# A change to a kernel

A Trainium2 kernel in raw Bass. Each change is traced through the code before it is run; then its result is given, and at the end why.

## The inputs

The reference program's inputs, by name, type and shape:

~~~text
x: float32 [2, 1024, 256]
ctx_1024: float32 [2, 64, 256]
mask_BxS2_if1: int32 [2, 64]
mask_BxS2_ik1: int32 [2, 64]
L0_attn_Wq: float32 [256, 256]
L0_attn_Wk: float32 [256, 64]
L0_attn_Wv: float32 [256, 64]
L0_attn_Wo: float32 [256, 256]
L0_xattn_Wq: float32 [256, 256]
L0_xattn_bq: float32 [256]
L0_xattn_Wk: float32 [256, 256]
L0_xattn_bk: float32 [256]
L0_xattn_Wv: float32 [256, 256]
L0_xattn_bv: float32 [256]
L0_xattn_Wo: float32 [256, 256]
L0_xattn_bo: float32 [256]
L0_ffn_gate_w: float32 [256, 8]
L0_ffn_bias: float32 [8]
L0_ffn_up_w: float32 [8, 256, 1024]
L0_ffn_up_b: float32 [8, 1024]
L0_ffn_down_w: float32 [8, 1024, 256]
L0_ffn_down_b: float32 [8, 256]
L0_ffn_sw_up: float32 [256, 1024]
L0_ffn_sb_up: float32 [1024]
L0_ffn_sw_down: float32 [1024, 256]
L0_ffn_sb_down: float32 [256]
L1_attn_time_mix_k: float32 [256]
L1_attn_time_mix_v: float32 [256]
L1_attn_time_mix_r: float32 [256]
L1_attn_time_decay: float32 [256]
L1_attn_time_first: float32 [256]
L1_attn_Wk: float32 [256, 256]
L1_attn_Wv: float32 [256, 256]
L1_attn_Wr: float32 [256, 256]
L1_attn_Wo: float32 [256, 256]
L1_attn_ln_w: float32 [256]
L1_attn_ln_b: float32 [256]
L1_xattn_Wq_w: float32 [256, 256]
L1_xattn_Wq_b: float32 [256]
L1_xattn_Wk_w: float32 [256, 256]
L1_xattn_Wk_b: float32 [256]
L1_ffn_w_gate: float32 [16, 256]
L1_ffn_w1_e: float32 [16, 128, 256]
L1_ffn_w3_e: float32 [16, 128, 256]
L1_ffn_w2_e: float32 [16, 256, 128]
L1_ffn_w1_s: float32 [256, 256]
L1_ffn_w3_s: float32 [256, 256]
L1_ffn_w2_s: float32 [256, 256]
~~~

## The kernel

This version passes the check below. Parts that the changes do not touch are left out, as marked.

~~~python
from contextlib import ExitStack
import numpy as np
import concourse.bass as bass
from concourse import mybir
F32 = mybir.dt.float32
BF16 = mybir.dt.bfloat16
I32 = mybir.dt.int32
ALU = mybir.AluOpType
ACT = mybir.ActivationFunctionType
AX_X = mybir.AxisListType.X
ds = bass.ds
P = 128
B, S, D = 2, 1024, 256
T = B * S
NT = T // P
TB = S // P
KD = D // P
NH, KVH, HD = 16, 4, 16
# ... lines 19 to 22 left out
def bcast(ap, dim, n):
    shape = list(ap.shape)
    shape.insert(dim, n)
    return ap.unsqueeze(dim).to_broadcast(shape)
# ... lines 27 to 29 left out
    def sb(self, name, shape, dt=F32):
        return self.stack.enter_context(self.nc.sbuf_tensor(f"{self.name}_{name}", shape, dt))
    def ps(self, name, shape, dt=F32):
        return self.stack.enter_context(self.nc.psum_tensor(f"{self.name}_{name}", shape, dt))
    def sem(self, name):
        s = self.stack.enter_context(self.nc.semaphore(f"{self.name}_{name}"))
        self.sems.append(s.num)
        return s
# ... lines 38 to 56 left out
class Chain:
    def __init__(self, eng, sem, passed=None):
        self.eng, self.sem, self.n, self.base, self.passed = eng, sem, 0, 0, passed
    def done(self, ins):
        ins.then_inc(self.sem, 1)
        self.n += 1
        return self.n
    def wait(self, n=None):
        self.eng.wait_ge(self.sem, self.base + (self.n if n is None else n))
        if self.passed is not None and not isinstance(self.base, int):
            settle(self.eng, self.passed)
    def link(self, ins):
        self.done(ins)
        self.wait()
    def enter(self, i, per):
        self.before, self.per = self.n, per
        self.base, self.n = self.n + i * per, 0
    def pause(self, tile):
        self.link(self.eng.memset(tile, 0.0))
    def leave(self, trips):
        assert self.n == self.per, (self.n, self.per)
        self.base, self.n = 0, self.before + self.per * trips
# ... lines 79 to 128 left out
    def __init__(self, plan, base, uses=TRANSPOSES + ("mx",)):
        self.plan, self.base, self.at, self.count = plan, base, [], [0] * len(base)
# ... lines 131 to 139 left out
        for (what, k), (bank, n) in zip(self.plan, self.at):
            yield what, k, bank, (self.base[bank] + n if bank is not None else None)
    def value(self, step):
        bank, n = self.at[self.plan.index(step)]
        return bank, self.base[bank] + n
    def after(self, times=1):
        return [b + times * c for b, c in zip(self.base, self.count)]
def looped(plan, i, banks, uses, before=None):
    placed = Placed(plan, [0] * banks, uses)
    placed.base = [b + i * c for b, c in zip(before or [0] * banks, placed.count)]
# ... lines 150 to 156 left out
def attention_stage(nc, a, G, y_sb, X):
    sc = Scope(nc, "att")
    sb, ps, sem = sc.sb, sc.ps, sc.sem
# ... lines 160 to 175 left out
    x_in, w_in, c_in = [pj.sem(f"x_in{n}") for n in range(3)], pj.sem("w_in"), pj.sem("c_in")
# ... lines 177 to 275 left out
    def build(eng, ch, i, p, ready, copies=True):
# ... lines 277 to 512 left out
class Cross0:
    SK = 64
    HH = NH // 2
    LOADS = 9
    def __init__(self, nc, up):
        self.sc = Scope(nc, "xw")
        sb = self.sc.sb
        lent = [up[:, e, :, :].rearrange("p k c -> p (k c)") for e in Globals.LENT]
        self.wx_f = lent[1].rearrange("p (n k c) -> p n k c", n=4, k=KD)
        self.wo = lent[0][:, 0:512].rearrange("p (k c) -> p k c", k=KD)
        self.spread = lent[0][:, 512:1536].rearrange("p (t k h d) -> p t k h d", t=XJ, k=KD, d=HD)
# ... lines 524 to 542 left out
        for to, name in ((self.wo, "Wo"), (self.wx_f, "WX"), (self.cT_f[:, :, :], "ctxT"), (self.mcol_i[:, :], "mask0c")):
# ... lines 544 to 549 left out
    def constants(self, pool):
        ch = Chain(pool, self.c_pool)
# ... lines 552 to 559 left out
        ch.link(pool.affine_select(out=self.bd[:, :], in_=self.bd[:, :], compare_op=ALU.is_ge, fill=0.0, base=0,
                                   pattern=[[-HD, self.HH]], channel_multiplier=1))
        ch.link(pool.affine_select(out=self.bd[:, :], in_=self.bd[:, :], compare_op=ALU.is_ge, fill=0.0, base=HD - 1,
                                   pattern=[[HD, self.HH]], channel_multiplier=-1))
        for u in range(2):
            part = self.ones2[self.SK * u:self.SK * u + self.SK, :, :, :]
            ch.link(pool.affine_select(out=part, in_=part, compare_op=ALU.not_equal, fill=1.0, base=-u,
                                       pattern=[[-2, XPAIRS], [0, 2], [1, NH]], channel_multiplier=0))
# ... lines 568 to 574 left out
        for b in range(B):
            ch.done(pool.affine_select(out=self.mask[:, b, 0, :], in_=self.mask[:, b, 0, :], compare_op=ALU.is_ge, fill=NEG,
                                       base=0, pattern=[[-1, self.SK]], channel_multiplier=1))
        for u in range(2):
            ch.done(pool.affine_select(out=self.cuts[:, u, :], in_=self.cuts[:, u, :], compare_op=ALU.is_ge, fill=NEG,
                                       base=self.SK * u, pattern=[[1, P]], channel_multiplier=-1))
# ... lines 581 to 584 left out
        for n in range(3):
            ch.link(pool.affine_select(out=self.sel[:, :, :, :], in_=self.sel[:, :, :, :], compare_op=ALU.not_equal, fill=1.0,
                                       base=-32 * n, pattern=[[-2, XPAIRS], [-1, 2], [0, self.SK]], channel_multiplier=1))
        for t in range(XJ):
            ch.done(pool.affine_select(out=self.spread[:, t, :, :, :], in_=self.spread[:, t, :, :, :],
                                       compare_op=ALU.not_equal, fill=1.0, base=-32 * t,
                                       pattern=[[-8, KD], [-1, 8], [0, HD]], channel_multiplier=1))
# ... lines 592 to 594 left out
XPAIRS = NH // 2
# ... lines 596 to 616 left out
        self.at, self.count, turn = {}, [0] * 8, {ring: 0 for ring in self.RINGS}
# ... lines 618 to 628 left out
def xattn_stage(nc, a, G, y_sb, X):
    sc = Scope(nc, "xa")
    sb, ps, sem = sc.sb, sc.ps, sc.sem
    J, SK, HH, NG, NP = XJ, X.SK, X.HH, XGROUPS, XPAIRS
    W, NPT = J * P, 8
    kbias, mask, causal, bd, sel, ones2 = X.kbias, X.mask, X.causal, X.bd, X.sel, X.ones2
    spread, VB, half, parts, pool_set = X.spread, X.VB, X.half, X.parts, X.pool_set
# ... lines 636 to 659 left out
    rest = sb("rest", [P, J, NH])
# ... lines 661 to 667 left out
    R = ps("R", [P, 8, 512])
# ... lines 669 to 684 left out
        bank, n = at[step]
        eng.wait_ge(ready[bank], n)
    def drained(eng, step):
        bank, n = at[step]
        eng.wait_ge(free[bank], n)
    def acquire(eng, step):
        bank, n = at[step]
# ... lines 692 to 697 left out
    with nc.Block() as block:
# ... lines 699 to 817 left out
        def _(dve):
# ... lines 819 to 822 left out
            ch.wait()
# ... lines 824 to 830 left out
            def moments(n, g, h):
                p = g % 2
                s = [ch.done(dve.bn_stats(st[n][p][:, j, :], xr[n][p][:, j, :])) for j in (2 * h, 2 * h + 1)]
                for m, j in enumerate((2 * h, 2 * h + 1)):
                    ch.wait(s[m])
                    last = dve.bn_aggr(mv[n][p][:, j, :], st[n][p][:, j, :])
                last.then_inc(var_ready[n], 1)
            for what, g, k in PLAN:
# ... lines 839 to 857 left out
                if what == "wo":
# ... lines 859 to 862 left out
                    dve.tensor_tensor(xr[0][p][:, j, :], R[:, bank, :].rearrange("p (j c) -> p j c", j=2),
                                      G.x_sb[:, tiles(g, k), :], ALU.add).then_inc(free[bank], 1)
# ... lines 865 to 898 left out
        def _(pe):
            for what, g, k in PLAN:
# ... lines 901 to 945 left out
                if what == "s":
# ... lines 947 to 952 left out
                    kind = 0 if opens(g) and t == 0 else 1
# ... lines 954 to 1003 left out
class Mixture0:
    E, K, F = 8, 2, 1024
    FB = F // P
    ITEMS = T * K // P + E - 1
def moe0_stage(nc, a, G, W):
    M = Mixture0
    E, K, F, FB, N = M.E, M.K, M.F, M.FB, M.ITEMS
    J, NX = 4, 4
    CE = NT * E
    Xd, Yd = a["Xd0"], a["Yd0"]
    SH = E
    C = 2 * P
    EARLY, GROUPS = NT // 4, NT // 2
    STORES = [len(range(p, N, 2)) for p in range(2)]
    sc = Scope(nc, "f0")
    sb, ps, sem = sc.sb, sc.ps, sc.sem
# ... lines 1020 to 1026 left out
    late = W.up[:, 0:E, :, :].rearrange("p e k f -> p (e k f)")
    hs_of = lambda m, at: m[:, at:at + 4096].rearrange("p (g b c) -> p g b c", g=2, b=FB)
    hs_early, hs_late = hs_of(work, 0), hs_of(late, 8192)
    xin = work[:, 0:1024].rearrange("p (n c) -> p n c", n=NX)
# ... lines 1031 to 1033 left out
    yo = work[:, 3584:4096].rearrange("p (b c) -> p b c", b=2)
    ga = late[:, 0:8192].rearrange("p (t r c) -> p t r c", t=NT, r=K)
    second = late[:, 12288:14336].rearrange("p (t c) -> p t c", t=8)
# ... lines 1037 to 1039 left out
    sg = sb("sg", [P, CE])
    top = sb("top", [P, NT, 8])
    ix = sb("ix", [P, NT, 8], mybir.dt.uint32)
    ixf = sb("ixf", [P, NT, K])
    hot = sb("hot", [P, K, E, NT], BF16)
    eye_e = sb("eye_e", [P, E])
    upper, ones = sb("upper", [P, P], BF16), sb("ones", [P, P], BF16)
    keep = sb("keep", [P, E, NT], BF16)
    one_f = sb("one_f", [P, E])
    steps = sb("steps", [P, NT])
# ... lines 1050 to 1058 stand in the diff
    idf = sb("idf", [1, N])
    ids = sb("ids", [1, N], I32)
    st = sb("st", [P, J, 6])
    mv = sb("mv", [P, NT, 2])
    rstd = sb("rstd", [P, NT])
    half = sb("half", [P, J])
    peaks = sb("peaks", [P, J])
    rest = sb("rest", [P, 16])
# ... lines 1067 to 1080 stand in the diff
    tr_ready, gelu_done = sem("tr_ready"), sem("gelu_done")
    dn_ready, dn_done = sem("dn_ready"), sem("dn_done")
    var_ready, rstd_ready, c_dve, c_pool = sem("var_ready"), sem("rstd_ready"), sem("c_dve"), sem("c_pool")
    FOURS = (2, 3, 0, 1, 2, 3)
    PARTS0 = [(0, 4), (4, 4), (8, 2), (10, 2), (12, 2), (14, 2)]
    with nc.Block() as block:
        @block.sync
# ... lines 1088 to 1104 stand in the diff
            pool.memset(half[:, :], -0.5)
            pool.memset(ones[:, :], 1.0)
            pool.memset(one_f[:, :], 1.0)
            pool.memset(keep[:, :, :], 1.0)
            ch.link(pool.memset(upper[:, :], 1.0))
            ch.done(pool.memset(keep[:, :, 0:1], 0.0))
            pool.affine_select(out=upper[:, :], in_=upper[:, :], compare_op=ALU.is_gt, fill=0.0, base=0,
# ... lines 1112 to 1141 stand in the diff
            def copy_four(n):
                at = 512 * (FOURS[n] % 2)
                act.wait_ge(turned[0], n + 1)
                if n in (2, 3):
                    act.wait_ge(logits, n - 1)
                act.activation(xTf[:, 0, at:at + 512], bank[:, 2 * (n % 2), :], ACT.Copy).then_inc(copied[0], 1)
            def shared_gelu(g):
                hs = hs_early if g < EARLY else hs_late
                if g >= 2:
                    act.wait_ge(sh_y, g - 1)
                for m in range(FB):
                    act.wait_ge(sh_up, FB * g + m + 1)
                    act.activation(hs[:, g % 2, m, :], bank[:, m % 4, 0:C], ACT.Gelu, bias=ub[:, SH, m:m + 1]
                                   ).then_inc(sh_gelu, 1)
            def gelu(u):
# ... lines 1157 to 1163 stand in the diff
                    if m == 0 and u:
                        act.wait_ge(dn_ready, u)
                    last = act.activation(hT[:, m, :], bank[:, TB_ + m // 4, (m % 4) * P:(m % 4 + 1) * P], ACT.Gelu,
                                          bias=ub[:, ds(e, 1), m])
# ... lines 1168 to 1173 left out
            act.wait_ge(b_in, 32)
            for g in range(EARLY):
                shared_gelu(g)
            act.wait_ge(ids_ready, 1)
# ... lines 1178 to 1188 stand in the diff
            tt = dve.tensor_tensor
            flat = lambda m: m[:, :, :].rearrange("p e t -> p (e t)")
            def copy_four(n, kk, b):
                at = 512 * (FOURS[n] % 2)
# ... lines 1193 to 1196 left out
            def choose():
                dve.wait_ge(w_in, 32)
                dve.wait_ge(logits, 4)
                tt(sg[:, :].rearrange("p (t e) -> p t e", e=E), bank[:, LOGITS, 0:CE].rearrange("p (t e) -> p t e", e=E),
                   bcast(gb[:, :], 1, NT), ALU.add).then_inc(biased, 1)
# ... lines 1202 to 1204 left out
                for t in range(NT):
                    ch.done(dve.max(top[:, t, :], sg[:, E * t:E * (t + 1)]))
                ch.wait()
                for t in range(NT):
                    ch.done(dve.max_index(ix[:, t, :], top[:, t, :], sg[:, E * t:E * (t + 1)]))
                ch.wait()
# ... lines 1211 to 1213 left out
                last.then_inc(hot_ready, 1)
                best = top[:, :, 0:K]
                ch.link(dve.tensor_reduce(tot[:, :], best, AX_X, ALU.add))
                ch.link(dve.tensor_scalar(tot[:, :], tot[:, :], 1e-6, None, ALU.add))
                ch.link(dve.reciprocal(tot[:, :], tot[:, :]))
                ch.link(tt(wgt[:, :, :], best, bcast(tot[:, :], 2, K), ALU.mult))
            def locate():
                dve.wait_ge(sums_ready, 1)
                before, total = bank[:, SUMS, 0:CE], bank[:, SUMS, CE:2 * CE]
                ch.link(dve.tensor_tensor_scan(flat(incl), flat(keep), total, 0.0, ALU.mult, ALU.add))
                ch.done(tt(flat(place), flat(incl), total, ALU.subtract))
                over = sg[:, :].rearrange("p (e t) -> p e t", e=E)
                ch.link(tt(over, bcast(incl[:, :, NT - 1], 2, NT), bcast(steps[:, :], 1, E), ALU.is_gt))
                ch.done(tt(flat(place), flat(place), before, ALU.add))
                ch.link(dve.tensor_reduce(tiles[:, :], over, AX_X, ALU.add))
                ch.link(dve.tensor_tensor_scan(ends[:, :], one_f[:, :], tiles[:, :], 0.0, ALU.mult, ALU.add))
                ch.link(tt(starts[:, :], ends[:, :], tiles[:, :], ALU.subtract))
                ch.link(dve.tensor_scalar(starts[:, :], starts[:, :], float(P), None, ALU.mult))
                ch.link(tt(place[:, :, :], place[:, :, :], bcast(starts[:, :], 2, NT), ALU.add))
# ... lines 1233 to 1243 stand in the diff
                   bcast(db[:, SH, :], 1, 2), ALU.add).then_inc(sh_kept, 1)
            def take_x(u):
                dve.wait_ge(xt_ready, u + 1)
                dve.tensor_copy(xT[:, u % 2, :, :], bank[:, XB + u % 2, 0:D].rearrange("p (k c) -> p k c", k=KD)
# ... lines 1248 to 1252 left out
            def take_down(u):
                p = u % 2
                e = dve.value_load(ids[0:1, u:u + 1], min_val=0, max_val=E - 1)
                dve.wait_ge(dn_ready, u + 1)
                if u >= 2:
                    dve.wait_ge(stored[p], 16 * (u // 2))
# ... lines 1259 to 1265 stand in the diff
            def add_shared(g):
                dve.wait_ge(sh_y, g + 1)
                tt(acc(2 * g, 2), bank[:, YB + g % 2, :], acc(2 * g, 2), ALU.add).then_inc(sh_kept, 1)
                dve.wait_ge(sh_kept, g + 1)
            def settle_some(i):
                t0, n = PARTS0[i]
                four, peak = range(t0, t0 + n), peaks[:, 0:n]
                ch.link(dve.tensor_reduce(peak, acc(t0, n).rearrange("p (t c) -> p t c", t=n), AX_X, ALU.max,
# ... lines 1274 to 1277 left out
                for j, t in enumerate(four):
                    ch.done(dve.scalar_tensor_tensor(acc(t), acc(t), peak[:, j:j + 1], G.x_sb[:, t, :], ALU.mult, ALU.add))
                ch.wait()
                for j, t in enumerate(four):
                    ch.done(dve.bn_stats(st[:, j, :], acc(t)))
                ch.wait()
# ... lines 1284 to 1286 left out
            def norm(i):
                dve.wait_ge(rstd_ready, i + 1)
                for t in range(PARTS0[i][0], sum(PARTS0[i])):
                    ch.done(dve.tensor_scalar(G.x_sb[:, t, :], acc(t), mv[:, t, 0:1], rstd[:, t:t + 1],
                                              ALU.subtract, ALU.mult))
            dve.wait_ge(consts, 1)
            for n in range(4):
# ... lines 1294 to 1299 stand in the diff
            dve.wait_ge(sh_gelu, FB * EARLY)
            take_x(0)
            take_up(0)
            take_x(1)
            for u in range(1, N):
                take_up(u)
                if u + 1 < N:
# ... lines 1307 to 1311 left out
            take_down(N - 1)
            for t in range(NT):
# ... lines 1314 to 1327 left out
            ch.wait()
        @block.tensor
        def _(pe):
            def turn_four(n):
                early = n < 4
                for kk in range(KD):
                    if early and n >= 2:
                        pe.wait_ge(copied[kk], n - 1)
                    if n == 4:
                        pe.wait_ge(xt_done, N)
# ... lines 1338 to 1340 left out
                    for j in range(J):
                        mm = pe.transpose(bank[:, b, j * P:(j + 1) * P], G.x_sb[:, J * FOURS[n] + j, kk * P:(kk + 1) * P],
                                          G.ident_f[:, :])
                    mm.then_inc(turned[kk], 1)
            def score(n):
                for kk in range(KD):
                    pe.wait_ge(copied[kk], n + 1)
                for j in range(J):
                    t, at = J * FOURS[n] + j, 512 * (FOURS[n] % 2) + P * j
                    for kk in range(KD):
                        mm = pe.matmul(bank[:, LOGITS, E * t:E * (t + 1)], xTf[:, kk, at:at + P], wg[:, kk, :],
                                       start=(kk == 0), stop=(kk == KD - 1))
                mm.then_inc(logits, 1)
            def count():
                pe.wait_ge(hot_ready, 1)
                for m, c in ((upper, 0), (ones, CE)):
                    for r in range(K):
# ... lines 1358 to 1363 stand in the diff
                    if FB * g + m >= 4:
                        pe.wait_ge(sh_gelu, FB * g + m - 3)
                    for kk in range(KD):
# ... lines 1367 to 1369 left out
            def shared_down(g):
                hs = hs_early if g < EARLY else hs_late
# ... lines 1372 to 1378 left out
                mm.then_inc(sh_y, 1)
            def expert(u):
                return pe.value_load(ids[0:1, u:u + 1], min_val=0, max_val=E - 1)
            def turn_x(u):
                pe.wait_ge(x_in[u % NX], 16 * (u // NX + 1))
# ... lines 1384 to 1388 left out
                mm.then_inc(xt_ready, 1)
# ... lines 1390 to 1408 left out
            def down(u, e):
                pe.wait_ge(gelu_done, 2 * u + 2)
                if u >= 2:
                    pe.wait_ge(dn_done, u - 1)
# ... lines 1413 to 1416 left out
            pe.wait_ge(w_in, 32)
# ... lines 1418 to 1428 left out
            shared_up(0)
            count()
            shared_up(1)
# ... lines 1432 to 1437 stand in the diff
            shared_down(3)
            pe.wait_ge(sh_gelu, FB * EARLY)
            pe.wait_ge(sh_kept, EARLY)
            pe.wait_ge(G.down_in, G.DOWN_LOADS)
            pe.wait_ge(G.up_late, G.LATE_LOADS)
            pe.wait_ge(ids_ready, 1)
# ... lines 1444 to 1447 left out
            for u in range(1, N):
# ... lines 1449 to 1451 left out
                if u + 1 < N:
# ... lines 1453 to 1459 left out
            pe.wait_ge(gelu_done, 2 * N)
# ... lines 1461 to 1464 left out
            pe.wait_ge(dn_done, N)
# ... lines 1466 to 1498 left out
def recurrent_stage(nc, a, G, experts1, route):
    sc = Scope(nc, "rx")
    sb, ps, sem = sc.sb, sc.ps, sc.sem
    J, H, NQ = QJ, QJ * P, QUARTERS
    S1 = S + 1
    SK = 64
# ... lines 1505 to 1543 left out
    R = ps("R", [P, 8, 512])
# ... lines 1545 to 1548 left out
    w_in, x_in, set_up, consts = sem("w_in"), sem("x_in"), sem("set_up"), sem("consts")
# ... lines 1550 to 1558 left out
        bank, n = at[step]
        eng.wait_ge(ready[bank], n)
    def drained(eng, step):
        bank, n = at[step]
        eng.wait_ge(free[bank], n)
    def acquire(eng, step):
        bank, n = at[step]
# ... lines 1566 to 1572 left out
    with nc.Block() as block:
        @block.sync
        def _(sp):
            sp.dma_start(cols[:, :, :], a["rwkv_cols"]).then_inc(w_in, 16)
            sp.dma_start(w[:, :, :, :], a["rwkv_w"]).then_inc(w_in, 16)
            for to, name in ((wkT, "xk1"), (ctxT, "ctxT"), (wq, "xq1"), (ctx, "ctx")):
                sp.dma_start(to[:, :, :], a[name]).then_inc(x_in, 16)
            sp.dma_start(bk[:, :], a["bk1"]).then_inc(x_in, 16)
            sp.dma_start(bq[:, :], a["bq1"]).then_inc(x_in, 16)
            sp.dma_start(m_i[:, :], a["mask1"].rearrange("b k -> (b k)").partition_broadcast(P)).then_inc(x_in, 16)
            experts1.prefetch(sp, a)
        @block.gpsimd
        def _(pool):
# ... lines 1586 to 1598 left out
            for what, q, k in PLAN:
# ... lines 1600 to 1602 left out
                if what == "df":
# ... lines 1604 to 1607 left out
                    pool.tensor_tensor(diff[:, :, :], xt[:, :, column(q, 0)], xt[:, :, column(q, 1)],
                                       ALU.subtract).then_inc(diff_ready, 1)
                if what == "kt" and k == 0:
                    pool.wait_ge(x_in, 16 * 7)
                    ch.link(pool.tensor_copy(m_f[:, :], m_i[:, :]))
                    ch.link(pool.tensor_scalar(scale[:, :], m_f[:, :], float(D) ** -0.5, None, ALU.mult))
                    pool.tensor_scalar(hide[:, :], m_f[0:1, :], 0.0, -1e9, ALU.is_equal, ALU.mult).then_inc(set_up, 1)
# ... lines 1615 to 1622 left out
        def _(act):
            act.wait_ge(w_in, 32)
            act.activation(decay[:, :], cols[:, 5, :], ACT.Sigmoid)
            act.activation(first[:, :], cols[:, 6, :], ACT.Exp).then_inc(consts, 1)
            for what, q, k in PLAN:
# ... lines 1628 to 1669 left out
                if what == "lg":
                    filled(act, step)
                    act.activation(route.ex[:, 0, :], R[:, bank, 0:route.CE], ACT.Exp, scale=-1.0).then_inc(free[bank], 1)
# ... lines 1673 to 1679 left out
        def _(dve):
# ... lines 1681 to 1687 left out
            for what, q, k in PLAN:
# ... lines 1689 to 1751 left out
                if what == "s":
# ... lines 1753 to 1757 left out
                    dve.tensor_tensor(sub[:, :, :], scores, bcast(top[:, :], 2, SK), ALU.subtract).then_inc(free[bank], 1)
                    drained(dve, step)
                    dve.sem_inc(sub_ready, 1)
                if what == "dn":
                    dve.wait_ge(exp_done, q + 1)
                    dve.tensor_reduce(den[:, :], e[:, :, :], AX_X, ALU.add).then_inc(den_ready, 1)
                    dve.wait_ge(den_ready, q + 1)
                    ch.done(dve.reciprocal(rden[p][:, :], den[:, :]))
                if what == "o":
# ... lines 1767 to 1769 left out
                    if k == 0:
                        ch.wait()
# ... lines 1772 to 1791 left out
        def _(pe):
            for what, q, k in PLAN:
# ... lines 1794 to 1801 left out
                if what == "kt":
                    pe.wait_ge(x_in, 16 * 7)
# ... lines 1804 to 1818 left out
                if what in ("k", "v", "r"):
                    n = "kvr".index(what)
                    if k == 0:
                        pe.wait_ge(w_in, 32)
# ... lines 1823 to 1876 left out
                if what == "ct":
                    pe.wait_ge(route.hot_ready, 1)
                    route.count(pe, 0, R[:, bank, :]).then_inc(ready[bank], 1)
# ... lines 1880 to 1886 left out
class Experts1:
    E, K, F = 16, 4, P
    EX = E + 2
    HALVES, TH = 2, NT // 2
    ROUTED = TH * P * K // P + E - 1
    ITEMS = HALVES * ROUTED
# ... lines 1893 to 1904 left out
class Route1:
    GR = 4
    def __init__(self, nc, W):
        self.W, GR = W, self.GR
        E, K, TH, R, HALVES = W.E, W.K, W.TH, W.ROUTED, W.HALVES
        self.CE = CE = TH * E
        self.scope = sc = Scope(nc, "r1")
        sb, sem = sc.sb, sc.sem
# ... lines 1913 to 1931 left out
        self.incl, self.place, self.over = sb("incl", [P, E, TH]), sb("place", [P, E, TH]), sb("over", [P, E, TH])
        self.tiles, self.ends, self.starts = sb("tiles", [P, E]), sb("ends", [P, E]), sb("starts", [P, E])
        self.picked = sb("picked", [P, K, E, TH])
        self.posf = sb("posf", [P, K, TH])
        self.pos = sb("pos", [P, HALVES, K, TH], I32)
# ... lines 1937 to 1942 left out
        self.rest = sb("rest", [P, 768])
        self.consts, self.hot_ready = sem("consts"), sem("hot_ready")
        self.pos_ready, self.ids_ready = sem("pos_ready"), sem("ids_ready")
        self.scattered = [sem(f"scattered{n}") for n in range(HALVES)]
    def constants(self, pool, ch):
        E, TH, R, GR = self.W.E, self.W.TH, self.W.ROUTED, self.GR
# ... lines 1949 to 1955 left out
        pool.affine_select(out=low[:, :, :], in_=low[:, :, :], compare_op=ALU.is_gt, fill=0.0, base=0,
                           pattern=[[1, GR], [-1, GR]], channel_multiplier=0)
        pool.affine_select(out=upper[:, :], in_=upper[:, :], compare_op=ALU.is_gt, fill=0.0, base=0,
                           pattern=[[1, P]], channel_multiplier=-1)
        pool.iota(self.steps[:, :], pattern=[[P, TH]], base=0, channel_multiplier=0, allow_small_or_imprecise_dtypes=True)
        pool.iota(self.eye_e[:, :], pattern=[[1, E]], base=0, channel_multiplier=0, allow_small_or_imprecise_dtypes=True)
# ... lines 1962 to 1968 stand in the diff
            pool.indirect_dma_start(Xd[:, :], bass.IndirectOffsetOnAxis(self.pos[:, n, r, s:s + 1], 0),
                                    G.x_sb[:, self.W.TH * n + s, :], None).then_inc(self.scattered[n], 16)
            ch.pause(rest)
    def choose(self, dve, ch, n, part):
        E, K, TH, GR, tt = self.W.E, self.W.K, self.W.TH, self.GR, dve.tensor_tensor
        ex, sg, ma, hi2, lo2, m1, mn, ml = self.ex, self.sg, self.ma, self.hi2, self.lo2, self.m1, self.mn, self.ml
        cmp_a, cmp_b, grank, less, top, ix, ixf = self.cmp_a, self.cmp_b, self.grank, self.less, self.top, self.ix, self.ixf
        if part == 0:
# ... lines 1977 to 1979 left out
            ch.done(tt(hi2[:, :, :], fours[:, :, :, 0], fours[:, :, :, 1], ALU.max))
            ch.link(tt(lo2[:, :, :], fours[:, :, :, 0], fours[:, :, :, 1], ALU.min))
            ch.done(tt(m1[:, :], hi2[:, :, 0], hi2[:, :, 1], ALU.max))
            ch.done(tt(mn[:, :], hi2[:, :, 0], hi2[:, :, 1], ALU.min))
            ch.link(tt(ml[:, :], lo2[:, :, 0], lo2[:, :, 1], ALU.max))
            ch.link(tt(mn[:, :], mn[:, :], ml[:, :], ALU.max))
            ch.link(tt(self.gsum[:, :, :].rearrange("p t g -> p (t g)"), m1[:, :], mn[:, :], ALU.add))
# ... lines 1987 to 1998 left out
        if part == 2:
            for s in range(TH):
                ch.done(dve.max(top[:, n, s, :], ma[:, E * s:E * (s + 1)]))
            ch.wait()
            for s in range(TH):
                ch.done(dve.max_index(ix[:, s, :], top[:, n, s, :], ma[:, E * s:E * (s + 1)]))
        if part == 3:
            ch.wait()
# ... lines 2007 to 2009 left out
            last.then_inc(self.hot_ready, 1)
    def locate(self, dve, ch, n, before, total):
        E, K, TH, R, tt = self.W.E, self.W.K, self.W.TH, self.W.ROUTED, dve.tensor_tensor
        incl, place, over, starts = self.incl, self.place, self.over, self.starts
# ... lines 2014 to 2025 left out
        ch.wait()
        ch.link(dve.tensor_reduce(self.posf[:, :, :], self.picked[:, :, :, :].rearrange("p r e t -> p r t e"), AX_X, ALU.add))
        dve.tensor_copy(self.pos[:, n, :, :], self.posf[:, :, :]).then_inc(self.pos_ready, 1)
    def owners(self, dve, ch, n):
        E, R = self.W.E, self.W.ROUTED
        past, idf = self.past, self.idf
        ch.link(dve.tensor_tensor(past[:, :, :], bcast(self.item[:, :], 2, E), bcast(self.ends[0:1, :], 1, R), ALU.is_ge))
        ch.link(dve.tensor_reduce(idf[:, :], past[:, :, :], AX_X, ALU.add))
        ch.link(dve.tensor_scalar(idf[:, :], idf[:, :], float(E - 1), None, ALU.min))
        dve.tensor_copy(self.ids[:, n, :], idf[:, :]).then_inc(self.ids_ready, 1)
# ... lines 2036 to 2041 left out
    def count(self, pe, n, to):
        CE = self.CE
# ... lines 2044 to 2048 left out
def moe1_stage(nc, a, G, W, route, out):
    E, K, F, TH, R = W.E, W.K, W.F, W.TH, W.ROUTED
    HALVES, J = W.HALVES, 4
    xTf, pos, ids, wgt = route.xTf, route.pos, route.ids, route.wgt
    scattered, pos_ready, ids_ready = route.scattered, route.pos_ready, route.ids_ready
    N = W.ITEMS // 2
    LAST = [(R - 1) // 2, N - 1]
    STORES = [[len(range(p, q + 1, 2)) for p in range(2)] for q in LAST]
    NX = 4
# ... lines 2058 to 2060 left out
    CE = TH * E
    Xd, Yd = a["Xd1"], a["Yd1"]
    w13, w2, gate = W.w13, W.w2, W.gate
    sc = Scope(nc, "f1")
    sb, ps, sem = sc.sb, sc.ps, sc.sem
    acc = sb("acc", [P, NT, D])
    ga = sb("ga", [P, TH, K, D])
    xin = sb("xin", [P, NX, 2, D])
# ... lines 2069 to 2072 left out
    yo = sb("yo", [P, 2, 2, D])
# ... lines 2074 to 2079 left out
    bank = ps("bank", [P, 8, 512])
    XB, UB, SB_, TB_, YB = 0, 2, 4, 4, 6
    x_in = [sem(f"x_in{n}") for n in range(NX)]
    stored = [sem(f"stored{p}") for p in range(2)]
    gathered = [sem(f"gathered{s}") for s in range(TH)]
    turned, copied = [sem(f"turned{k}") for k in range(KD)], [sem(f"copied{k}") for k in range(KD)]
    logits, exp_done = sem("logits"), sem("exp_done")
    sums_ready = sem("sums_ready")
    sh_gate, sh_up, sh_silu, sh_prod = sem("sh_gate"), sem("sh_up"), sem("sh_silu"), sem("sh_prod")
    sh_y, sh_added = sem("sh_y"), sem("sh_added")
    xt_ready, xt_done = sem("xt_ready"), sem("xt_done")
# ... lines 2091 to 2097 left out
    with nc.Block() as block:
        @block.sync
        def _(sp):
            def load(q):
                n = q % NX
                if q >= NX:
                    sp.wait_ge(xt_ready, q - NX + 1)
                if q == 0:
                    sp.wait_ge(scattered[0], 16 * SCATTERS)
                if q == LAST[0]:
                    sp.wait_ge(scattered[1], 16 * SCATTERS)
                sp.dma_start(xin[:, n, :, :], Xd[2 * P * q:2 * P * (q + 1), :].rearrange("(i p) c -> p i c", p=P)
                             ).then_inc(x_in[n], 16)
            def keep_result(q):
                sp.wait_ge(y_done, q + 1)
                sp.dma_start(Yd[2 * P * q:2 * P * (q + 1), :].rearrange("(i p) c -> p i c", p=P), yo[:, q % 2, :, :]
                             ).then_inc(stored[q % 2], 16)
# ... lines 2115 to 2124 left out
        def _(pool):
# ... lines 2126 to 2129 left out
            def spread(n):
                t0, t1 = NORMS[n]
                pool.wait_ge(var_ready, t1)
                ch.link(pool.tensor_scalar(rstd[:, t0:t1], mv[:, t0:t1, 1], LN_EPS, None, ALU.add))
                pool.tensor_tensor(rstd[:, t0:t1], rstd[:, t0:t1], half[:, 0:t1 - t0], ALU.pow).then_inc(rstd_ready, 1)
            for n in range(HALVES):
                for p in range(2):
                    pool.wait_ge(stored[p], 16 * STORES[n][p])
                for s in range(TH):
                    if n:
                        pool.wait_ge(weighed, s + 1)
                    for r in range(K):
                        pool.indirect_dma_start(ga[:, s, r, :], None, Yd[0:P * R * (n + 1), :],
                                                bass.IndirectOffsetOnAxis(pos[:, n, r, s:s + 1], 0)).then_inc(gathered[s], 16)
# ... lines 2144 to 2152 left out
        def _(act):
# ... lines 2154 to 2157 left out
            act.activation(route.ex[:, 1, :], bank[:, SB_ + 1, 0:CE], ACT.Exp, scale=-1.0).then_inc(exp_done, 1)
# ... lines 2159 to 2172 left out
            def result(q):
                p = q % 2
                act.wait_ge(dn_ready, q + 1)
                if q >= 2:
                    act.wait_ge(stored[p], 16 * (q // 2))
# ... lines 2178 to 2187 left out
        def _(dve):
            ch = Chain(dve, c_dve)
            tt = dve.tensor_tensor
            def shared_product(m):
# ... lines 2192 to 2194 left out
                if i >= 2:
                    dve.wait_ge(sh_y, 2 * (i - 1))
                tt(hs[:, i % 2, s, :], gs[:, s, :], bank[:, 2 * s + 1, :], ALU.mult).then_inc(sh_prod, 1)
            def shared_sum(i):
                for b in range(2):
                    t = J * i + 2 * b
                    dve.wait_ge(sh_y, 2 * i + b + 1)
                    tt(acc[:, t:t + 2, :].rearrange("p t c -> p (t c)"), bank[:, YB + b, :],
                       G.x_sb[:, t:t + 2, :].rearrange("p t c -> p (t c)"), ALU.add).then_inc(sh_added, 1)
# ... lines 2204 to 2239 left out
            def weigh(n, s, r):
                t = TH * n + s
                if r == 0:
                    dve.wait_ge(gathered[s], 16 * K * (n + 1))
# ... lines 2244 to 2293 left out
        def _(pe):
# ... lines 2295 to 2309 left out
            def count():
                pe.wait_ge(route.hot_ready, 2)
                pe.wait_ge(exp_done, 1)
                route.count(pe, 1, bank[:, SB_ + 1, :]).then_inc(sums_ready, 1)
# ... lines 2314 to 2325 left out
            def shared_down(i):
                pe.wait_ge(sh_prod, 2 * i + 2)
                for b in range(2):
# ... lines 2329 to 2334 left out
                    mm.then_inc(sh_y, 1)
            def experts(q):
                if q == 0:
                    pe.wait_ge(ids_ready, 1)
                if q == LAST[0]:
                    pe.wait_ge(ids_ready, 2)
# ... lines 2341 to 2345 left out
            def turn_x(q):
                pe.wait_ge(x_in[q % NX], 16 * (q // NX + 1))
# ... lines 2348 to 2353 left out
                mm.then_inc(xt_ready, 1)
# ... lines 2355 to 2394 left out
            pe.wait_ge(pos_ready, 2)
# ... lines 2396 to 2409 left out
            pe.wait_ge(xt_done, N)
            pe.wait_ge(h_done, N)
# ... lines 2412 to 2414 left out
            pe.wait_ge(y_done, N)
# ... lines 2416 to 2423 left out
class Globals:
    CONSTS = 1
    def __init__(self, nc, a, sc):
        self.nc, self.a = nc, a
        self.x_sb = sc.sb("x", [P, NT, D])
# ... lines 2429 to 2434 left out
        self.zeroed = sc.sem("zeroed")
        self.up_in, self.up_late, self.down_in = sc.sem("up_in"), sc.sem("up_late"), sc.sem("down_in")
        self.zero = sc.sb("zero", [P, D])
# ... lines 2438 to 2442 left out
    def constants(self, pool):
        pool.memset(self.zero[:, :], 0.0)
# ... lines 2445 to 2449 left out
        for ident in (self.ident_f, self.ident_b):
            pool.affine_select(out=ident[:, :], in_=ident[:, :], compare_op=ALU.not_equal, fill=1.0, base=0,
                               pattern=[[-1, P]], channel_multiplier=1)
        pool.affine_select(out=self.causal_q[:, 384:512], in_=self.causal_q[:, 384:512], compare_op=ALU.is_ge,
                           fill=NEG, base=0, pattern=[[-1, P]], channel_multiplier=1)
        pool.affine_select(out=self.causal_k[:, :], in_=self.causal_k[:, :], compare_op=ALU.is_ge,
                           fill=NEG, base=0, pattern=[[1, P]], channel_multiplier=-1).then_inc(self.const_ready, 1)
    LENT = (6, 7)
# ... lines 2458 to 2466 stand in the diff
    def prefetch_lent(self, sp):
        for e in self.LENT:
            sp.dma_start(self.W.up[:, e, :, :], self.a["up_w"][e]).then_inc(self.up_late, 16)
    def prefetch_down(self, sp):
        for e in range(8):
            sp.dma_start(self.W.down[:, e, :, :], self.a["down_w"][e]).then_inc(self.down_in, 16)
def build(nc, a, out):
# ... lines 2474 to 2482 stand in the diff
    G.W.up = wu.sb("up", [P, 9, KD, 1024])
    ysc = Scope(nc, "ysc")
    y_sb = ysc.sb("y", [P, B * KVH, TB, REP * HD])
    X = Cross0(nc, G.W.up)
# ... lines 2487 to 2491 left out
    G.W.down = wd.sb("down", [P, 9, 8, D])
# ... lines 2493 to 2495 left out
    experts1 = Experts1(nc)
# ... lines 2497 to 2501 left out
def rope_tables():
    half = HD // 2
    inv = (np.float32(1.0) / np.float32(10000.0) ** (np.arange(half, dtype=np.float32) / np.float32(half))).astype(np.float32)
# ... lines 2505 to 2511 left out
def layouts(inputs):
# ... lines 2513 to 2544 left out
    F = P
# ... lines 2546 to 2563 left out
~~~

## The check

Each version is built for the chip and then run in the instruction-level simulator with its race detector on. The run must end, and the outputs must be finite and agree with the reference within bounds. A version can fail by a data race, a semaphore race, a deadlock, NaN or inf, wrong values, a read of memory that it has not written, or a refusal by the build. The simulator fills memory that was never written with NaN and refuses most reads of bytes that still belong to an earlier tile.

## Change 1, to the kernel above

~~~diff
--- before.py
+++ after.py
@@ -1050,9 +1050,24 @@
     scratch = first[:, :, :].rearrange("p t c -> p (t c)")
     incl, place = [scratch[:, at:at + CE].rearrange("p (e t) -> p e t", e=E) for at in (0, CE)]
     past = scratch[0:1, 2 * CE:2 * CE + N * E].rearrange("o (n e) -> o n e", e=E)
+    M2 = K * NT
+    AT = 2 * CE + N * E
+    reached = scratch[:, AT:AT + M2 * (N + 1)].rearrange("p (m n) -> p m n", n=N + 1)
+    AT += M2 * (N + 1)
+    found = scratch[:, AT:AT + 2 * N].rearrange("p (w n) -> p w n", n=N)
+    destf, tokf = scratch[:, AT + 2 * N:AT + 3 * N], scratch[:, AT + 3 * N:AT + 4 * N]
+    lent = late[:, 12288:16384]
+    lane_hot = lent[:, 0:M2 * P // 2].bitcast(BF16).rearrange("p (m c) -> p m c", c=P)
+    AT = M2 * P // 2
+    marks = lent[:, AT:AT + M2 * N].bitcast(BF16).rearrange("p (m w n) -> p m w n", w=2, n=N)
+    AT += M2 * N
+    lanes, edges = lent[:, AT:AT + P], lent[:, AT + P:AT + P + N + 1]
+    AT += P + N + 1
+    order, own = lent[:, AT:AT + M2], lent[:, AT + M2:AT + M2 + 1]
+    blk, lane = lent[:, AT + M2 + 1:AT + 2 * M2 + 1], lent[:, AT + 2 * M2 + 1:AT + 3 * M2 + 1]
     tiles, ends, starts = sb("tiles", [P, E]), sb("ends", [P, E]), sb("starts", [P, E])
     posf = sb("posf", [P, K, NT])
-    pos = sb("pos", [P, K, NT], I32)
+    inv = sb("inv", [P, 2, N], I32)
     tot = sb("tot", [P, NT])
     wgt = sb("wgt", [P, NT, K])
     item = sb("item", [1, N])
@@ -1067,14 +1082,15 @@
     bank = ps("bank", [P, 8, 512])
     UB, TB_, XB, YB = 0, 2, 4, 6
     LOGITS, SUMS = 4, 5
-    w_in, b_in, scattered, sh_down_in = sem("w_in"), sem("b_in"), sem("scattered"), sem("sh_down_in")
+    w_in, b_in, x_stored, sh_down_in = sem("w_in"), sem("b_in"), sem("x_stored"), sem("sh_down_in")
     x_in = [sem(f"x_in{n}") for n in range(NX)]
     stored = [sem(f"stored{p}") for p in range(2)]
     gathered = [sem(f"gathered{t}") for t in range(NT)]
     consts = sem("consts")
     turned, copied = [sem(f"turned{k}") for k in range(KD)], [sem(f"copied{k}") for k in range(KD)]
     logits, biased, exp_done = sem("logits"), sem("biased"), sem("exp_done")
-    hot_ready, sums_ready, pos_ready, ids_ready = sem("hot_ready"), sem("sums_ready"), sem("pos_ready"), sem("ids_ready")
+    hot_ready, sums_ready, ids_ready = sem("hot_ready"), sem("sums_ready"), sem("ids_ready")
+    marked, turned_round, inv_ready = sem("marked"), sem("turned_round"), sem("inv_ready")
     sh_up, sh_gelu, sh_y, sh_kept = sem("sh_up"), sem("sh_gelu"), sem("sh_y"), sem("sh_kept")
     xt_ready, xt_done = sem("xt_ready"), sem("xt_done")
     up_ready, up_done = sem("up_ready"), sem("up_done")
@@ -1088,17 +1104,19 @@
         def _(sp):
             sp.dma_start(wg[:, :, :], a["gate0"]).then_inc(w_in, 16)
             sp.dma_start(gb[:, :], a["gate_b0"].partition_broadcast(P)).then_inc(w_in, 16)
+            sp.dma_start(Xd[0:1, :], G.zero[0:1, :]).then_inc(x_stored, 16)
+            sp.dma_start(Xd[1:T + 1, :].rearrange("(t p) c -> p t c", p=P), G.x_sb[:, :, :]).then_inc(x_stored, 16)
             sp.dma_start(ub[:, :, :], a["up_b"]).then_inc(b_in, 16)
             sp.dma_start(W.down[:, SH, :, :], a["down_w"][SH]).then_inc(sh_down_in, 16)
             sp.dma_start(db[:, :, :], a["down_b"].partition_broadcast(P)).then_inc(b_in, 16)
             G.prefetch_down(sp)
+            sp.wait_ge(turned_round, 1)
             G.prefetch_lent(sp)
-            sp.wait_ge(sh_y, EARLY)
-            sp.wait_ge(scattered, 16 * K * NT)
-            for u in range(N):
-                if u >= NX:
-                    sp.wait_ge(xt_ready, u + 1 - NX)
-                sp.dma_start(xin[:, u % NX, :], Xd[u * P:(u + 1) * P, :]).then_inc(x_in[u % NX], 16)
+            results = Yd[1:K * T + 1, :].rearrange("(r t p) c -> p r t c", r=K, p=P)
+            for p in range(2):
+                sp.wait_ge(stored[p], 16 * STORES[p])
+            for t in range(NT):
+                sp.dma_start(ga[:, t, :, :], results[:, :, t, :]).then_inc(gathered[t], 16)
         @block.gpsimd
         def _(pool):
             ch = Chain(pool, c_pool)
@@ -1112,30 +1130,35 @@
                                pattern=[[1, P]], channel_multiplier=-1)
             pool.iota(steps[:, :], pattern=[[P, NT]], base=0, channel_multiplier=0, allow_small_or_imprecise_dtypes=True)
             pool.iota(eye_e[:, :], pattern=[[1, E]], base=0, channel_multiplier=0, allow_small_or_imprecise_dtypes=True)
+            pool.iota(lanes, pattern=[[1, P]], base=0, channel_multiplier=0, allow_small_or_imprecise_dtypes=True)
+            pool.iota(edges, pattern=[[P, N + 1]], base=0, channel_multiplier=0, allow_small_or_imprecise_dtypes=True)
+            pool.iota(order, pattern=[[1, M2]], base=0, channel_multiplier=0, allow_small_or_imprecise_dtypes=True)
+            pool.iota(own, pattern=[[1, 1]], base=1, channel_multiplier=1, allow_small_or_imprecise_dtypes=True)
             pool.iota(item[:, :], pattern=[[1, N]], base=0, channel_multiplier=0,
                       allow_small_or_imprecise_dtypes=True).then_inc(consts, 1)
-            pool.wait_ge(G.zeroed, 32)
-            pool.wait_ge(pos_ready, 1)
-            for t in range(NT):
-                for r in range(K):
-                    pool.indirect_dma_start(Xd[:, :], bass.IndirectOffsetOnAxis(pos[:, r, t:t + 1], 0),
-                                            G.x_sb[:, t, :], None).then_inc(scattered, 16)
-                    ch.pause(rest[:, :])
+            def fetch(u):
+                pool.indirect_dma_start(xin[:, u % NX, :], None, Xd[:, :],
+                                        bass.IndirectOffsetOnAxis(inv[:, 0, u:u + 1], 0)).then_inc(x_in[u % NX], 16)
+            def keep_result(u):
+                pool.wait_ge(dn_done, u + 1)
+                pool.indirect_dma_start(Yd[:, :], bass.IndirectOffsetOnAxis(inv[:, 1, u:u + 1], 0),
+                                        yo[:, u % 2, :], None).then_inc(stored[u % 2], 16)
+            pool.wait_ge(x_stored, 32)
+            pool.wait_ge(inv_ready, 1)
+            pool.wait_ge(sh_y, EARLY - 1)
+            for u in range(NX):
+                fetch(u)
+            for u in range(N):
+                keep_result(u)
+                if u + NX < N:
+                    pool.wait_ge(xt_ready, u + 1)
+                    fetch(u + NX)
             def spread(i):
                 pool.wait_ge(var_ready, i + 1)
                 t0, t1 = PARTS0[i][0], sum(PARTS0[i])
                 ch.link(pool.tensor_scalar(rstd[:, t0:t1], mv[:, t0:t1, 1], LN_EPS, None, ALU.add))
                 pool.tensor_tensor(rstd[:, t0:t1], rstd[:, t0:t1], half[:, 0:t1 - t0], ALU.pow).then_inc(rstd_ready, 1)
-            for p in range(2):
-                pool.wait_ge(stored[p], 16 * STORES[p])
-            for t in range(NT):
-                for r in range(K):
-                    pool.indirect_dma_start(ga[:, t, r, :], None, Yd[:, :],
-                                            bass.IndirectOffsetOnAxis(pos[:, r, t:t + 1], 0)).then_inc(gathered[t], 16)
-                    ch.pause(rest[:, :])
-                if t in (7, 11):
-                    spread((t - 7) // J)
-            for i in range(2, len(PARTS0)):
+            for i in range(len(PARTS0)):
                 spread(i)
         @block.scalar
         def _(act):
@@ -1157,7 +1180,6 @@
                 e = act.value_load(ids[0:1, u:u + 1], min_val=0, max_val=E - 1)
                 if u:
                     act.wait_ge(dn_done, u)
-                    act.dma_start(Yd[(u - 1) * P:u * P, :], yo[:, (u - 1) % 2, :]).then_inc(stored[(u - 1) % 2], 16)
                 for m in range(FB):
                     if m % 4 == 0:
                         act.wait_ge(tr_ready, 2 * u + m // 4 + 1)
@@ -1178,11 +1200,8 @@
             for u in range(N):
                 gelu(u)
             act.wait_ge(dn_done, N)
-            act.dma_start(Yd[(N - 1) * P:N * P, :], yo[:, (N - 1) % 2, :]).then_inc(stored[(N - 1) % 2], 16)
             for g in range(EARLY, GROUPS):
                 shared_gelu(g)
-            for p in range(2):
-                act.wait_ge(stored[p], 16 * STORES[p])
         @block.vector
         def _(dve):
             ch = Chain(dve, c_dve)
@@ -1233,11 +1252,29 @@
                 for r in range(K):
                     ch.link(tt(incl[:, :, :], hot[:, r, :, :], place[:, :, :], ALU.mult))
                     ch.link(dve.tensor_reduce(posf[:, r, :], incl[:, :, :].rearrange("p e t -> p t e"), AX_X, ALU.add))
-                dve.tensor_copy(pos[:, :, :], posf[:, :, :]).then_inc(pos_ready, 1)
+            def owners():
                 ch.link(tt(past[:, :, :], bcast(item[:, :], 2, E), bcast(ends[0:1, :], 1, N), ALU.is_ge))
                 ch.link(dve.tensor_reduce(idf[:, :], past[:, :, :], AX_X, ALU.add))
                 ch.link(dve.tensor_scalar(idf[:, :], idf[:, :], float(E - 1), None, ALU.min))
                 dve.tensor_copy(ids[:, :], idf[:, :]).then_inc(ids_ready, 1)
+            def mark():
+                where = posf[:, :, :].rearrange("p r t -> p (r t)")
+                ch.link(tt(reached, bcast(where, 2, N + 1), bcast(edges, 1, M2), ALU.is_ge))
+                ch.done(tt(marks[:, :, 1, :], reached[:, :, 0:N], reached[:, :, 1:N + 1], ALU.subtract))
+                ch.link(dve.tensor_reduce(blk, reached[:, :, 0:N], AX_X, ALU.add))
+                ch.link(dve.tensor_scalar(lane, blk, -float(P), float(P), ALU.mult, ALU.add))
+                ch.link(tt(lane, lane, where, ALU.add))
+                ch.link(dve.tensor_scalar(marks[:, :, 0, :], marks[:, :, 1, :], own, None, ALU.mult))
+                ch.link(tt(marks[:, :, 1, :], marks[:, :, 1, :], bcast(order, 2, N), ALU.mult))
+                tt(lane_hot, bcast(lane, 2, P), bcast(lanes, 1, M2), ALU.is_equal).then_inc(marked, 1)
+            def invert():
+                dve.wait_ge(turned_round, 1)
+                ch.link(dve.tensor_copy(found, bank[:, LOGITS, 0:2 * N].rearrange("p (w n) -> p w n", n=N)))
+                ch.link(dve.scalar_tensor_tensor(destf, found[:, 1, :], float(P), found[:, 0, :], ALU.mult, ALU.add))
+                ch.link(dve.tensor_scalar(tokf, destf, float(T), None, ALU.is_gt))
+                ch.link(dve.scalar_tensor_tensor(tokf, tokf, -float(T), destf, ALU.mult, ALU.add))
+                ch.done(dve.tensor_copy(inv[:, 0, :], tokf))
+                dve.tensor_copy(inv[:, 1, :], destf).then_inc(inv_ready, 1)
             def keep_shared(g):
                 dve.wait_ge(sh_y, g + 1)
                 tt(acc(2 * g, 2).rearrange("p (t c) -> p t c", t=2), bank[:, YB + g % 2, :].rearrange("p (t c) -> p t c", t=2),
@@ -1259,7 +1296,7 @@
                 tt(yo[:, p, :], bank[:, YB + p, 0:D], db[:, ds(e, 1), :].rearrange("p o c -> p (o c)"), ALU.add
                    ).then_inc(dn_done, 1)
             def combine(t):
-                dve.wait_ge(gathered[t], 16 * K)
+                dve.wait_ge(gathered[t], 16)
                 for r in range(K):
                     other = db[:, SH, :] if t >= 8 and r == 0 else acc(t)
                     ch.link(dve.scalar_tensor_tensor(acc(t), ga[:, t, r, :], wgt[:, t, r:r + 1], other, ALU.mult, ALU.add))
@@ -1294,6 +1331,10 @@
                 copy_four(n, 1, 2 * (n % 2) + 1)
             choose()
             locate()
+            mark()
+            owners()
+            invert()
+            ch.wait()
             dve.wait_ge(b_in, 32)
             for g in range(EARLY):
                 keep_shared(g)
@@ -1358,6 +1399,12 @@
                         mm = pe.matmul(bank[:, SUMS, c:c + CE], m[:, :], hot[:, r, :, :].rearrange("p e t -> p (e t)"),
                                        start=(r == 0), stop=(r == K - 1))
                 mm.then_inc(sums_ready, 1)
+            def turn_round():
+                pe.wait_ge(marked, 1)
+                for m in range(M2):
+                    mm = pe.matmul(bank[:, LOGITS, 0:2 * N], lane_hot[:, m, :], marks[:, m, :, :].rearrange("p w n -> p (w n)"),
+                                   start=(m == 0), stop=(m == M2 - 1))
+                mm.then_inc(turned_round, 1)
             def shared_up(g):
                 at = C * (g % EARLY)
                 for m in range(FB):
@@ -1432,6 +1479,7 @@
             pe.wait_ge(sh_down_in, 16)
             shared_down(0)
             shared_up(2)
+            turn_round()
             shared_down(1)
             shared_up(3)
             shared_down(2)
@@ -1962,7 +2010,7 @@
         pool.iota(self.item[:, :], pattern=[[1, R]], base=0, channel_multiplier=0,
                   allow_small_or_imprecise_dtypes=True).then_inc(self.consts, 1)
     def scatter(self, pool, ch, G, Xd, n, lo, hi, rest):
-        pool.wait_ge(G.zeroed, 32)
+        pool.wait_ge(G.zeroed, 16)
         pool.wait_ge(self.pos_ready, n + 1)
         for m in range(lo, hi):
             s, r = m // self.W.K, m % self.W.K
@@ -2458,9 +2506,8 @@
     UP_LOADS, LATE_LOADS, DOWN_LOADS = 7 * 16, 2 * 16, 8 * 16
     def prefetch_up(self, sp):
         sp.wait_ge(self.const_ready, 1)
-        for Xd, n in ((self.a["Xd0"], Mixture0.ITEMS), (self.a["Xd1"], Experts1.ITEMS)):
-            rows_of = Xd.rearrange("(n p) c -> p n c", p=P)
-            sp.dma_start(rows_of, bcast(self.zero[:, :], 1, n)).then_inc(self.zeroed, 16)
+        rows_of = self.a["Xd1"].rearrange("(n p) c -> p n c", p=P)
+        sp.dma_start(rows_of, bcast(self.zero[:, :], 1, Experts1.ITEMS)).then_inc(self.zeroed, 16)
         for e in range(9):
             if e not in self.LENT:
                 sp.dma_start(self.W.up[:, e, :, :], self.a["up_w"][e]).then_inc(self.up_in, 16)
@@ -2474,9 +2521,8 @@
     gs = Scope(nc, "g")
     G = Globals(nc, a, gs)
     a = dict(a)
-    for M, n in ((Mixture0, "0"), (Experts1, "1")):
-        a["Xd" + n] = nc.dram_tensor("Xd" + n, (P * M.ITEMS, D), F32, kind="Internal").ap()
-        a["Yd" + n] = nc.dram_tensor("Yd" + n, (P * M.ITEMS, D), F32, kind="Internal").ap()
+    for name, count in (("Xd0", T + 1), ("Yd0", Mixture0.K * T + 1), ("Xd1", P * Experts1.ITEMS), ("Yd1", P * Experts1.ITEMS)):
+        a[name] = nc.dram_tensor(name, (count, D), F32, kind="Internal").ap()
     G.a = a
     wu, wd = Scope(nc, "wu"), Scope(nc, "wd")
     G.W = Weights()
~~~

### Trace

1. Hunks in order.
- 1050: new views in `scratch` (`reached`, `found`, `destf`, `tokf`) and in `late[:, 12288:16384]` (`lane_hot`, `marks`, `lanes`, `edges`, `order`, `own`, `blk`, `lane`); `pos` becomes `inv` [128,2,39] I32.
- 1067: `scattered` and `pos_ready` go; `x_stored`, `marked`, `turned_round`, `inv_ready` come.
- Sync: stores zero row and `x_sb` to `Xd`, `prefetch_lent` delayed, `xin` loads removed, plain `ga` loads added.
- Pool: four iotas; `fetch` and `keep_result` indirect DMAs; scatter and gather loops removed.
- Scalar: `Yd` stores and final waits removed.
- Vector: `owners`, `mark`, `invert`; `combine` waits 16.
- Tensor: `turn_round` into bank LOGITS (4).
- Route1 and Globals: `zeroed` 32 becomes 16; DRAM shapes change.

2. Sizes. N = 2048·2/128 + 7 = 39, E = 8, CE = 128, M2 = 32. In `scratch`: 256 + 312 = 568; `reached` 32·40 = 1280 ends at 1848; `found` 78 to 1926; `destf` to 1965; `tokf` to 2004. The shape of `first` is not printed, but `acc` for t < 8 at 256 columns suggests 2048. In `lent`: `lane_hot` takes 2048 words = 4096 bf16 = 32·128; `marks` 1248 words = 2496 bf16 = 32·2·39, ends at 3296; `lanes` to 3424; `edges` (40) to 3464; `order` to 3496; `own` 3496; `blk` to 3529; `lane` to 3561, under 4096. No overlap. `inv` adds 184 bytes per partition; the total cannot be formed.

3. Is the inversion arithmetic right? `reached[m,n]` = (pos ≥ 128n), so pos = 300 gives n = 0, 1, 2 set; the difference marks only n = 2; `blk` = 3; `lane` = -384 + 128 + 300 = 44. Top edge: `edges[39]` = 4992 exceeds every position. Marks hold p+1 ≤ 128 and m ≤ 31, both exact in bf16. The matmul sums `lane_hot.T @ marks`; each (lane, block) has at most one source, so the fp32 sum is exact. dest = 128m + p + 1 with m = 16r + t, range 1..4096. `tokf`: dest 2048 stays 2048, dest 2049 becomes 1, dest 4096 becomes 2048. `Xd[1:T+1]` in (t p) order holds token t·128+p at that row. `Yd[1:K*T+1]` is read as (r t p), the same order. Shapes 2049 and 4097 fit.

4. Does each real Yd row get written before its read? Each assignment has one slot, so rows 1..4096 are each written once. `sp` waits `stored[0]` ≥ 320 and `stored[1]` ≥ 304, matching 20 and 19 scatters. `Xd` row 0 is written by the first store and `pool.wait_ge(x_stored, 32)` is the full count of both stores.

5. Lent memory. The iotas run before the `consts` increment on the last one, and vector waits `consts`. `mark` writes after that. Tensor reads until `turned_round`, and `sp.wait_ge(turned_round, 1)` comes before `prefetch_lent`. Does vector touch `lent` after `marked`? `owners` uses `past`, `idf`, `ids`; `invert` uses `scratch`. That closes.

6. Vector dependencies. `marks[:, :, 1]` is `done`, then the `blk` link waits for both. `own` multiplies after it, then the in-place order product is linked, then `lane_hot` raises `marked`. In `invert`, `inv[:, 0]` is only `done` and the next copy raises `inv_ready`; is the first copy covered for Pool? The Trainium skill gives VectorE a strict FIFO queue, and `moments` uses the same last-instruction increment over two `bn_aggr`. Vector itself does not read `inv`. The last copy still reads `destf` when `ch.wait()` passes; the first overwrite of column 1926 is `keep_shared(3)`, behind its wait for `sh_y` 4.

7. Bank 4. The logits are read in `choose`, long before `marked`, which `turn_round` awaits. The group starts with `start=(m == 0)` and nothing else opens in that bank meanwhile: `shared_up` uses 0..3, `shared_down` 6 and 7, SUMS is 5. `invert` reads after `turned_round`. The next writer is `turn_x(0)` (XB = 4), after `pe.wait_ge(sh_kept, EARLY)`, and `keep_shared` runs after `invert`.

8. Can the early phase lock? Tensor: up(0), count, up(1), down(0), up(2), turn_round. Scalar `shared_gelu(2)` needs `sh_y` 1, given by down(0). up(2) needs gelus only up to item 20, reachable. Vector reaches `mark` after `sums_ready` from `count`. down(2) probably needs `sh_kept`; it stands after `turn_round`, so vector is already free. No cycle.

9. Expert loop. `xin` covers `work` 0:1024, in the parity-0 half of `hs_early` (0:2048). Its last early reader is down(2), `sh_y` = 3, and Pool waits `EARLY - 1` = 3. `shared_gelu(3)` writes 2048:4096. Trips: u = 0 fetches 0..3, `keep_result(0)` waits `dn_done` 1, `xt_ready` 1, fetch 4. Middle u = 20: fetch 24 into slot 0 after `xt_ready` 21, when `x_in[0]` had reached 96. Last fetch at u = 34 is 38. Tensor runs transposes about two ahead of `down`, while four are fetched, so no cycle. `x_in[n]` has one DMA in flight. For `stored[p]`, `take_down(u)` waits 16·(u//2) before `yo`, so each parity has one scatter in flight as well.

10. Padding lanes have dest 0: gather repeats row 0 (a source may repeat) and scatter repeats `Yd` row 0. The Trainium skill warns that duplicate scatter indices keep one writer's data; row 0 is outside `Yd[1:...]`, so values are safe. But scatters u and u+1 may both be in flight, since nothing makes `keep_result(u+1)` wait for `stored[u % 2]`, and wholly padded trailing blocks both write row 0. Would the detector report it? The earlier code let many scatters on declared `Xd[:, :]` overlap on the same queue, though with distinct rows, so whole-range overlap there was not reported. Index-exact tracking would report this one. The printed lines do not settle that.

11. Tail. `ga` load t writes `late[:, 0:8192]` after every `stored`, which implies `dn_done` N and all up matmuls. One DMA per `gathered[t]` gives 16, matching `combine`. `x_sb` is overwritten by vector only after these, hence after `x_stored`. `spread(0..5)` follows `var_ready` order. `yo` has no other reader after the removed scalar stores.

12. `zeroed` now receives 16 once, and the printed wait asks 16. Another wait on 32 in hidden lines cannot be ruled out, but none is printed. Pool's moe0 wait is gone together with its fill. Net two more semaphores.

13. Weighing: arithmetic, banks, lending and counts all close. The riskiest access is the repeated write of `Yd` row 0 by neighbouring scatters, harmless to values because `results` starts at row 1. The lent region is closed by `sp.wait_ge(turned_round, 1)`. The forecast is a pass, with a data race on row 0 as the main alternative.

Verdict before the run: it passes the check (chance of passing: 70 in 100).

### Result

The version failed with a data race.

~~~text
RaceCondition: Single-core race (core 0)
WRITE(Yd0) without proper synchronization with prior op WRITE(Yd0) that updates f0_stored0 to 288, but this WRITE only waited on f0_stored0 >= 272. Both are SDMA packets (numbered per (queue, engine) ring, over the whole run, in the order their producers registered them): prior is packets on SWDGE queue 0 (qPoolDynamic) engines 4,5,6,7,8,9,10,11,12,13,14,15 (#72 on engine 0); current is packets on SWDGE queue 0 (qPoolDynamic) engines 0,1,2,3,4,5,6,7,8,9,10,11,12,13,14,15 (#74 on engine 0): the two DMAs spray these bytes over their engines differently (or the simulator does not know which engin [cut]
Prior Instruction I-6335 :  PL DMACopy out=[dt.float32@Yd0_set:[[256, 4097], [1, 256]]] in=[dt.float32@f0_work_set+3584:[[4096, 128], [1, 256]], dt.int32@f0_inv_set+73:[[78, 128], [1, 1]], R[Pool_last_index_6333]] queue=qPoolDynamic mode=Copy oob_is_err=True cce_op=AluOpType.bypass single_packet=False ant_dge_precooked=False  update:S[f0_stored0]+=16
Current Instruction I-6343 :  PL DMACopy out=[dt.float32@Yd0_set:[[256, 4097], [1, 256]]] in=[dt.float32@f0_work_set+3840:[[4096, 128], [1, 256]], dt.int32@f0_inv_set+74:[[78, 128], [1, 1]], R[Pool_last_index_6341]] queue=qPoolDynamic mode=Copy oob_is_err=True cce_op=AluOpType.bypass single_packet=False ant_dge_precooked=False  update:S[f0_stored1]+=16
~~~

## Trying a fix

Step 10 found it: I-6335 is scatter 34 (index column 73 = 39 + 34), raising f0_stored0 to 288; I-6343 is scatter 35, ordered only after 272. Both repeat row 0 of Yd0. A repair must make each scatter await its predecessor, whose semaphore has the other parity.

~~~diff
--- before.py
+++ after.py
@@ -1142,4 +1142,6 @@
             def keep_result(u):
                 pool.wait_ge(dn_done, u + 1)
+                if u:
+                    pool.wait_ge(stored[(u - 1) % 2], 16 * ((u - 1) // 2 + 1))
                 pool.indirect_dma_start(Yd[:, :], bass.IndirectOffsetOnAxis(inv[:, 1, u:u + 1], 0),
                                         yo[:, u % 2, :], None).then_inc(stored[u % 2], 16)
~~~

Scatter 35 now waits for f0_stored0 at 288, and scatter 34 for f0_stored1 at 272, so every two scatters are ordered. The wait needs only a DMA already issued, so it adds no cycle, and the next increment of that semaphore is issued after it. The counts of 320 and 304 stay. Repeats of row 0 inside one scatter remain, but no read takes that row. The unseen tail, from the ga loads on, is the main risk. Chance of passing: 86 in 100.

The patched version passed the check.

The run confirms that ordering the scatters clears the report; the patched version was not run on a chip. It gives more order than needed: scatters that share no row wait too, and the overlap of neighbours is given up. The cause's "must make each scatter await its predecessor" is too strong: padding lanes with rows of their own in a larger `Yd0` would also serve. Those rows must enter `inv[:, 1, :]` alone: `tokf` is computed from `destf`, and a row above 4096 there would send the gather past the last row of `Xd0`.

## Why change 1 failed

By the Trainium skill's page on DMA, sharing a queue does not order two writes by separate DMAs; a wait on the first one's completion does. Before the change none was needed: `act.dma_start` stored block u - 1 to rows of its own, `Yd[(u - 1) * P:u * P, :]`.

On a chip the values would survive (not run): `results` starts at row 1, so row 0 is never read, whichever write lands last.

The trace in hindsight. Step 10 found the pair and then let it go, closing with "The printed lines do not settle that". They pointed one way. The passing kernel issued its scatters with `Xd[:, :]` as output and no wait on `scattered` between them. Unless the detector trusted the order of one queue, whole-range tracking would have reported them, so comparison by indexed rows was the likelier reading. The failing run bears it out: scatters 0 and 1 have no wait between them either and share a queue, yet the report comes at 34 and 35. Row 0 repeats, so the report should have been expected. Step 13 then took "harmless to values" as a reason to forecast a pass, though the check fails on any data race.

Step 10 also named only wholly padded blocks. A last used block with some padding, followed by a wholly padded one, is enough, and is likely what happened here.

To carry over. When a change sends padding lanes of successive indirect scatters to one dummy row, check that any two of them that may write that row are ordered, for instance by a wait on the first one's completion, or that scatters which can be in flight together use different dummy rows. A row nobody reads still counts as a write-write race for this check.
